# A change to a kernel

A Trainium2 kernel in raw Bass. Each change is traced through the code before it is run; then its result is given, and at the end why.

## The inputs

From the reference program:

~~~python
kernel_name = 'mk_xattn_ffn_d2_seqx_r4_b32a1e'
~~~

The reference program's inputs, by name, type and shape:

~~~text
x: float32 [32, 128, 256]
ctx_1024: float32 [32, 128, 256]
mask_BxSxS2_ik1: int32 [32, 128, 128]
L0_ffn_w_gate: float32 [768, 256]
L0_ffn_w_up: float32 [768, 256]
L0_ffn_w_down: float32 [256, 768]
L1_xattn_Wq: float32 [256, 1024]
L1_xattn_bq: float32 [1024]
L1_xattn_Wk: float32 [256, 1024]
L1_xattn_bk: float32 [1024]
L1_xattn_Wv: float32 [256, 1024]
L1_xattn_bv: float32 [1024]
L1_xattn_Wo: float32 [1024, 256]
L1_xattn_bo: float32 [256]
L1_xattn_ln_gamma: float32 [256]
L1_xattn_ln_beta: float32 [256]
L1_ffn_W1: float32 [8, 256, 1024]
L1_ffn_b1: float32 [8, 1024]
L1_ffn_W2: float32 [8, 1024, 256]
L1_ffn_b2: float32 [8, 256]
L1_ffn_Wr: float32 [256, 8]
L1_ffn_br: float32 [8]
~~~

## The kernel

This version passes the check below. Parts that the changes do not touch are left out, as marked.

~~~python
from contextlib import ExitStack
from itertools import product
from math import prod
import concourse.bass as bass
from concourse import mybir
ALU = mybir.AluOpType
ACT = mybir.ActivationFunctionType
BF16 = mybir.dt.bfloat16
AX_X = mybir.AxisListType.X
F32 = mybir.dt.float32
F32R = mybir.dt.float32r
F16 = mybir.dt.float16
# ... lines 13 to 43 left out
def attention0(nc, ident, ident_loaded, eye, weights, yT, ymax, x, ctx, ctx_blocks, mask_t, x1_dram, gateT, b1T, b1T_dram, w2_dram):
# ... lines 45 to 49 left out
    with ExitStack() as ctx_stack:
# ... lines 51 to 83 left out
        mv1 = sb("mv1", [P, 2, 2])
        eps = sb("eps", [P, 1])
        var1 = sb("var1", [P, 2, 1])
        rstd1 = sb("rstd1", [P, 2, 1])
        y = sb("y", [P, 2, D])
        ps_score = psum("ps_score", [P, 2, HALF, P])
        ps_probT = psum("ps_probT", [P, 2, HB, P])
        ps_qy = psum("ps_qy", [P, 2, ND, P])
        ps_out = psum("ps_out", [P, BANK])
        out_heads = ps_out[:].rearrange("p (h w) -> p h w", w=VW)
        x_loaded = [sem(f"x_loaded{c}") for c in range(5)]
        v_loaded = [sem(f"v_loaded{c}") for c in range(4)]
        mask_loaded = sem("mask_loaded")
        keys_loaded = [sem(f"keys_loaded{s}") for s in range(2)]
        x1_stored = sem("x1_stored")
        keys_zero = sem("keys_zero")
        consts = sem("consts")
        mask_ready = sem("mask_ready")
        v_ready = sem("v_ready")
        outT_ready = sem("outT_ready")
        out_turned = sem("out_turned")
        stats0_done = sem("stats0_done")
        mv0_done = sem("mv0_done")
        var0_done = sem("var0_done")
        rstd0_done = sem("rstd0_done")
        q_centred = sem("q_centred")
        q_in_ready = sem("q_in_ready")
        qy_done = sem("qy_done")
        qT_ready = sem("qT_ready")
        yT_ready = sem("yT_ready")
        scores_done = sem("scores_done")
        max_done = sem("max_done")
        shifted = sem("shifted")
        exp_done = sem("exp_done")
        probT_done = sem("probT_done")
        probT_ready = sem("probT_ready")
        out_done = sem("out_done")
        inv_done = sem("inv_done")
        out_read = sem("out_read")
        x1_ready = sem("x1_ready")
        stats1_done = sem("stats1_done")
        mv1_done = sem("mv1_done")
        var1_done = sem("var1_done")
        rstd1_done = sem("rstd1_done")
        y_ready = sem("y_ready")
        y_max_done = sem("y_max_done")
        PAIR_DMAS = HALF
        NQ = NH // HB
        COLS = FF * D // P
        PIECES = COLS // P
        GROUPS = PIECES // HB
        w_up, upT = weights
        w_sb = sb("w", [P, COLS])
        w_blocks = w_sb[:].rearrange("p (n k) -> p n k", k=BLOCK)
        w_rounded = probT[:].rearrange("p q h k -> p (q h k)").bitcast(I16)[:, 0:COLS].rearrange("p (n k) -> p n k", k=BLOCK)
        w_scale = sb("w_scale", [P, COLS // BLOCK])
        w_inv = sb("w_inv", [P, COLS // BLOCK])
        w_banks = ps_score[:].rearrange("p a (b h) k -> p (a b) (h k)", h=HB)
        PIECE = 4 * D * 4
        x_at, v_at = top, top + NB * D * 4
        behind = top + (NF * NB * P + NF * NB * P // 2) * 4
        assert nc.sbuf_base <= behind - PIECE
        places = [x_at + i * PIECE for i in (0, 1, 2, 3)] + [v_at + i * PIECE for i in (0, 4)] + [x_at + i * PIECE for i in (4, 5)]\
            + [v_at + i * PIECE for i in (1, 2, 3)] + [behind + i * PIECE for i in (-1, 0, 1)] + [v_at + i * PIECE for i in (5, 6)]
        w2 = [nc.alloc_sbuf_tensor_at(f"a_w2_{i}", [P, 4, D], F32, offset=at) for i, at in enumerate(places)]
        w2_loaded = sem("w2_loaded")
        b1_loaded = sem("b1_loaded")
        relu_b1_ready = sem("relu_b1_ready")
        idle_part = sem("idle_part")
        w_loaded = sem("w_loaded")
        w_done = sem("w_done")
        w_turned = sem("w_turned")
        ahead_done = sem("ahead_done")
        X_PARTS = ((0, 2), (2, 8), (8, 16), (16, 24), (24, 32))
        def load_first_keys(engine, pair, slot, heads):
            engine.wait_ge(keys_zero, slot + 1)
# ... lines 160 to 166 stand in the diff
                    for j in range(HALF):
                        rows = slice(HD0 * j, HD0 * (j + 1))
                        for_j = keys[rows, slot, :, j % 2, :, :]
                        sp.dma_start(for_j, ctx_blocks[pair, j]).then_inc(keys_loaded[slot], 16)
                def load_x(c):
                    part = slice(*X_PARTS[c])
                    sp.dma_start(x_sb[:, part, :], x[part].rearrange("b t d -> t b d")).then_inc(x_loaded[c], 16)
                def load_v(c):
                    part = slice(8 * c, 8 * (c + 1))
                    sp.dma_start(v_raw[:, part, :], ctx[part].rearrange("b t d -> t b d")).then_inc(v_loaded[c], 16)
                def load_mask(c):
                    if c >= 1:
                        sp.wait_ge(mask_ready, c)
                    sp.dma_start(mask_int[:], mask_t[:, 8 * c:8 * (c + 1), :]).then_inc(mask_loaded, 16)
                load_x(0)
                sp.dma_start(ident[:], eye).then_inc(ident_loaded, 16)
                sp.dma_start(w_sb[:].rearrange("p (o i) -> p o i", i=D), w_up.rearrange("(o p) i -> p o i", p=P)).then_inc(w_loaded, 16)
                load_mask(0)
                load_first_keys(sp, 0, 0, range(0, HALF, 2))
                load_x(1)
                load_v(0)
                load_first_keys(sp, 1, 1, range(HALF))
                for c in range(2, 5):
                    load_x(c)
                    if c < 4:
                        load_mask(c - 1)
                def store_x1(b):
                    sp.wait_ge(x1_ready, b + 1)
                    sp.dma_start(x1_dram[b], x_sb[:, b, :]).then_inc(x1_stored, 16)
                def step(b, u, pair):
                    if u % 2 == 1 and inside(b, 0, NB - 5):
                        sp.wait_ge(scores_done, b + 1)
                        load_keys(pair + 2, u // 2)
                    if inside(b, 2, NB + 1):
                        store_x1(b - 2)
                def load_w2(pieces):
                    for i in pieces:
                        g, f = divmod(i, FB)
                        for j in range(4):
                            sp.dma_start(w2[i][:, j, :], w2_dram[4 * g + j][:, f, :]).then_inc(w2_loaded, 16)
                for b in range(UN):
                    step(b, b, b // 2)
                    if b == 1:
                        load_mask(3)
                        sp.dma_start(b1T[:], b1T_dram).then_inc(b1_loaded, 16)
                        load_v(1)
                    if b == 3:
                        load_v(2)
                        load_v(3)
                with sp.Fori(1, 5) as i:
                    for u in range(UN):
                        step(UN * i + u, u, 2 * i + u // 2)
                for b in range(20, NB + 2):
                    step(b, b % UN, b // 2)
                    if b == 22:
                        sp.wait_ge(x1_stored, 16 * 16)
                        sp.wait_ge(v_ready, 20)
                        load_w2((0, 1, 2, 3, 4, 5))
                    if b == 24:
                        load_w2((8, 9, 10, 11, 12, 13))
                    if b == 30:
                        sp.wait_ge(x1_stored, 16 * 24)
                        sp.wait_ge(v_ready, 28)
                        load_w2((6, 7, 14, 15))
                sp.wait_ge(x1_stored, 16 * NB)
                sp.wait_ge(w2_loaded, 64 * 2 * FB)
            @block.gpsimd
            def _(pool):
                def values(b, s):
                    if inside(b, 2, NB - 1):
                        pool.wait_ge(out_done, NQ * (b - 1))
                    src = v_raw[:, b, :].rearrange("p (h w) -> p h w", w=HD0)
                    pool.tensor_copy(v_ones[:, s, :, 0:HD0], src).then_inc(v_ready, 1)
                for slot in range(2):
                    pool.memset(keys[:, slot], 0.0).then_inc(keys_zero, 1)
                pool.memset(power[:], -0.5).then_inc(consts, 1)
# ... lines 243 to 316 left out
            @block.tensor
# ... lines 318 to 431 left out
            @block.vector
# ... lines 433 to 538 left out
            @block.scalar
# ... lines 540 to 603 left out
def feed_forward0(nc, ident, yT, ymax, upT, gateT, downT, w_gate, w_down, x1_dram, x2_dram, mv2, rstd2, b1T, w2,
# ... lines 605 to 614 left out
    with ExitStack() as stack:
# ... lines 616 to 673 left out
        power = sb("power", [P, NB])
        ps = stack.enter_context(nc.psum_tensor("b_ps", [P, 8, BANK], F32))
        consts = sem("consts")
        part_max = sem("part_max")
        max_turned = sem("max_turned")
        max_spread = sem("max_spread")
        all_max = sem("all_max")
        scalars = sem("scalars")
        scale_ready = sem("scale_ready")
        w_high = sem("w_high")
        w_ready = sem("w_ready")
        y_rounded = sem("y_rounded")
        y_high = sem("y_high")
        y_ready = sem("y_ready")
        product_done = sem("product_done")
        copied = sem("copied")
        max_done = sem("max_done")
        up_ready = sem("up_ready")
        sig_done = sem("sig_done")
        sig_rounded = sem("sig_rounded")
        silu_done = sem("silu_done")
        silu_quant = sem("silu_quant")
        inner_done = sem("inner_done")
        inner_rounded = sem("inner_rounded")
        inner_high = sem("inner_high")
        inner_ready = sem("inner_ready")
        down_done = sem("down_done")
        bk_loaded = sem("bk_loaded")
        raw_loaded = [sem(f"raw_loaded{s}") for s in range(2)]
        split_high = sem("split_high")
        split_ready = sem("split_ready")
        split_stored = [sem(f"split_stored{s}") for s in range(2)]
        gate_loaded = sem("gate_loaded")
        gate_quantised = sem("gate_quantised")
        gate_turned = sem("gate_turned")
        gate_copied = sem("gate_copied")
        down_loaded = sem("down_loaded")
        down_quantised = sem("down_quantised")
        down_turned = sem("down_turned")
        down_copied = sem("down_copied")
        w_loaded, ctx_loaded, (wv_high_loaded, wv_low_loaded) = pool_loaded
        block_done = sem("block_done")
        block_copied = sem("block_copied")
        block_stored = [sem(f"block_stored{n}") for n in range(NO)]
        quant_ready = sem("quant_ready")
        idle_part = sem("idle_part")
        idle_ready = sem("idle_ready")
        idle_stored = sem("idle_stored")
        wq_loaded = sem("wq_loaded")
        x1_loaded = [sem(f"x1_loaded{s}") for s in range(4)]
        x2_ready = sem("x2_ready")
        wq_high_done = sem("wq_high_done")
        ahead_loaded = sem("ahead_loaded")
        stats_done = sem("stats_done")
        mv_done = sem("mv_done")
        var_done = sem("var_done")
        rstd_done = sem("rstd_done")
        Y, UP, GATE, SILU, INNER = range(5)
        TILES = CH // P
        FB = FE // P
        ITEMS = 4 + NC
        BLOCKS = KEY_BLKS
        KEYS = BLOCKS * NC
        ALL = 2 * KEYS
        BANKS = 7
        DOWN_BANK = 3
        FIRST_TILES = 2
        assert (2 * KEY_BLKS * NC - BANKS + 6 + 2) % BANKS == DOWN_BANK
        PIECES = ND * FF // P
        GROUPS = PIECES // 4
        TURN_FROM = ALL - 8
        WK, CONTEXT, WV = 0, 2, 2 + NC
        def bank(n):
            return (n + 6 + (2 if n >= TURN_FROM else 0)) % BANKS
        def turned_bank(g):
# ... lines 749 to 755 stand in the diff
                    if inside(t, 4, NB - 1):
                        sp.wait_ge(x2_ready, t - 3)
                    sp.dma_start(x1_sb[:, s, :], x1_dram[t]).then_inc(x1_loaded[s], 16)
                    if inside(t, 3, NB - 1):
                        store(t - 3, (s + 1) % 4)
                def store_idle(g):
                    for j in range(4):
                        sp.dma_start(idle_dram[4 * g + j:4 * g + j + 1], idle[g][32 * j:32 * j + 1]).then_inc(idle_stored, 16)
                def store(t, s):
                    sp.wait_ge(x2_ready, t + 1)
                    sp.dma_start(x2_dram[t], x2_sb[:, s, :]).then_inc(x2_stored[s], 16)
                def load_raw(k):
                    if k >= 2:
                        sp.wait_ge(split_ready, k - 1)
                    if k in (WK, WK + 1, WV, WV + 1):
                        src, first = (wk_dram, k - WK) if k < CONTEXT else (wv_dram, k - WV)
                    else:
                        src, first = ctx_t, k - CONTEXT
                    sp.dma_start(split_raw[:, k % 2].rearrange("p (k n) -> p k n", k=ND), src[:, :, first * CH:(first + 1) * CH])\
                      .then_inc(raw_loaded[k % 2], 16)
                def store_split(k):
                    sp.wait_ge(split_ready, k + 1)
                    sp.dma_start(split_dram[k], split[k % 2].bitcast(F32)).then_inc(split_stored[k % 2], 16)
                def store_block(n):
                    sp.wait_ge(block_copied, n + 1)
                    out = outs[n % NO]
                    if n < KEYS:
                        c, blk = divmod(n, BLOCKS)
                        sp.dma_start(keys_dram[2 * c:2 * c + 2, :, blk, :].rearrange("r p t -> p r t"),
                                     out[:].rearrange("p (r t) -> p r t", r=2)).then_inc(block_stored[n % NO], 16)
                    else:
                        c, rest = divmod(n - KEYS, BLOCKS)
                        h, t = divmod(rest, TILES)
                        sp.dma_start(values_dram[TILES * c + t][:, h * CH:(h + 1) * CH], out[:]).then_inc(block_stored[n % NO], 16)
                load_raw(0)
                load_raw(1)
                sp.dma_start(bk[:], bk_dram).then_inc(bk_loaded, 16)
                sp.dma_start(downT[:].rearrange("p k n -> p (k n)").rearrange("p (o i) -> p o i", i=FF),
                             w_down.rearrange("(o p) i -> p o i", p=P)).then_inc(down_loaded, 16)
                store_idle(0)
                sp.wait_ge(idle_part, 1)
                sp.dma_start(gate_raw[:].rearrange("p (o i) -> p o i", i=D), w_gate.rearrange("(o p) i -> p o i", p=P)).then_inc(gate_loaded, 16)
                sp.wait_ge(idle_ready, 1)
                store_idle(1)
                for k in range(ITEMS):
                    store_split(k)
                    if k + 2 < ITEMS:
                        load_raw(k + 2)
                for n in range(ALL):
                    store_block(n)
                sp.wait_ge(block_done, ALL)
                sp.dma_start(wq_raw[:], wq_dram).then_inc(wq_loaded, 16)
                for n in range(NO):
                    sp.wait_ge(block_stored[n], 16 * ((ALL + NO - 1 - n) // NO))
                for t in range(4):
                    step(t, t)
                with sp.Fori(1, NB // 4) as i:
                    for s in range(4):
                        step(4 * i + s, s)
                for t in range(NB - 3, NB):
                    store(t, t % 4)
                sp.wait_ge(wq_loaded, 16)
                sp.wait_ge(idle_stored, 128)
            @block.gpsimd
            def _(pool):
                def load_half(k, h):
                    pool.dma_start(w_parts[:, h].rearrange("p a k n -> p a (k n)"), split_dram[k].bitcast(F32R)).then_inc(w_loaded[h], 16)
                def load_part(turn, a):
                    pool.dma_start(ctx_parts[turn % 2][a][:].rearrange("p k n -> p (k n)"), split_dram[CONTEXT + turn % NC][:, a, :].bitcast(F32R))\
                        .then_inc(ctx_loaded[turn % 2], 16)
                def load_contexts(first, end):
                    for turn in range(first, end):
                        if turn >= 2:
                            pool.wait_ge(block_done, BLOCKS * (turn - 1))
                        load_part(turn, 0)
                        load_part(turn, 1)
                def maximum(n):
                    pool.wait_ge(part_max, n + 1)
                    pool.partition_all_reduce(one[:, 1, :], one[:, 0, :], P, bass.bass_isa.ReduceOp.max).then_inc(all_max, 1)
                pool.memset(power[:], -0.5).then_inc(consts, 1)
                pool.wait_ge(consts, 1)
                pool.partition_all_reduce(one[:, 6, :], power[:, 0:1], P, bass.bass_isa.ReduceOp.max).then_inc(all_max, 1)
                for semaphore in finished:
                    pool.sem_clear(semaphore)
                maximum(UP)
                for s in range(2):
                    pool.wait_ge(split_stored[s], 16 * ITEMS // 2)
                load_part(0, 0)
                pool.wait_ge(y_ready, 2 * NC)
                load_half(WK, 0)
                load_half(WK + 1, 1)
                pool.wait_ge(product_done, (2 * NC - 1) * NF)
                load_part(0, 1)
                pool.wait_ge(product_done, 2 * NC * NF)
                load_contexts(1, 2)
                pool.dma_start(wv_high[:].rearrange("p k n -> p (k n)"), split_dram[WV][:, 0, :].bitcast(F32R)).then_inc(wv_high_loaded, 16)
                maximum(GATE)
                load_contexts(2, 9)
                pool.wait_ge(block_done, KEYS - 4)
                pool.dma_start(w_parts[:, 0, 1].rearrange("p k n -> p (k n)"), split_dram[WV][:, 1, :].bitcast(F32R)).then_inc(wv_low_loaded, 16)
                maximum(SILU)
                pool.wait_ge(block_done, KEYS)
                load_half(WV + 1, 1)
                load_contexts(9, 16)
                maximum(INNER)
                pool.wait_ge(consts, 1)
                for n, (first, end) in enumerate(((0, NB - 2 * TILES), (NB - 2 * TILES, NB - TILES))):
                    pool.wait_ge(mv_done, end)
                    part = slice(first, end)
                    pool.tensor_scalar(var2[:, part], mv2[:, part, 1], EPS, None, ALU.add).then_inc(var_done, 1)
                    pool.wait_ge(var_done, n + 1)
                    pool.tensor_tensor(rstd2[:, part], var2[:, part], power[:, part], ALU.pow).then_inc(rstd_done, 1)
            @block.tensor
            def _(pe):
                for j in range(4):
                    pe.matmul(ps[32 * j:32 * (j + 1), 7, 0:D], b1T[:, 4 + j, 0:1].to_broadcast([P, 32]), w2[0][:, j, :],
                              start=True, stop=False)
                pe.wait_ge(part_max, 1)
                pe.transpose(ps[0:1, 6, 0:P], one[:, 0, :], ident[:]).then_inc(max_turned, 1)
                pe.wait_ge(max_spread, 1)
                pe.transpose(ps[:, 6, P:P + 1], max_row, ident[0:1, 0:1]).then_inc(max_turned, 1)
                for f in range(1, FB):
                    for j in range(4):
                        last = pe.matmul(ps[32 * j:32 * (j + 1), 7, 0:D], b1T[:, 4 + j, f:f + 1].to_broadcast([P, 32]), w2[f][:, j, :],
                                         start=False, stop=(f == FB - 1))
                last.then_inc(idle_part, 1)
                def turn(flat, g, dst, columns):
                    for q in range(4):
                        k, o = divmod(4 * g + q, PIECES // (columns // P))
                        piece = (o * (columns // P) + k) * P
                        last = pe.transpose(ps[:, dst, q * P:(q + 1) * P], flat[:, piece:piece + P], ident[:])
                    return last
                def turn_gate(g, dst):
                    if g == 0:
                        pe.wait_ge(gate_quantised, 6)
                    if g == 1:
                        pe.wait_ge(idle_ready, 1)
                    if g == 2:
                        pe.wait_ge(gate_copied, 1)
                    turn(gate_raw, g, dst, D).then_inc(gate_turned, 1)
                def turn_down(g):
                    if g == 0:
                        pe.wait_ge(down_quantised, 12)
                    else:
                        pe.wait_ge(block_copied, TURN_FROM + g - BANKS)
                    turn(downT[:].rearrange("p k n -> p (k n)"), g, turned_bank(g), FF).then_inc(down_turned, 1)
                for m, factor in enumerate((up_parts, gate_parts)):
                    def chunk(c, s):
                        pe.wait_ge(y_ready, c + NC * m + 1)
                        for f in range(NF):
                            n = NF * (c + NC * m) + f
                            if inside(n, NF, 2 * NC * NF):
                                pe.wait_ge(copied, n - NF + 1)
                            first = isinstance(c, int) and (m, c) == (0, 0)
                            for j, (k, (a, b)) in enumerate(product(range(ND), PARTS)):
                                y_part = y_first[:, b, k, :] if first else y_parts[:, s, b, k, :]
                                last = pe.matmul(ps[:, f, :], factor[a][:, k, f * P:(f + 1) * P], y_part,
                                                 start=(j == 0), stop=(j == ND * len(PARTS) - 1))
                            last.then_inc(product_done, 1)
                    pe.wait_ge(w_ready, m + 1)
                    for c in range(4 if m == 0 else 2):
                        chunk(c, c % 2)
                    if m == 0:
                        turn_gate(0, 6)
                        turn_gate(1, 7)
                        chunk(4, 0)
                        turn_gate(2, 6)
                        for c in range(5, NC):
                            chunk(c, c % 2)
                    else:
                        with pe.Fori(1, NC // 2) as i:
                            for s in range(2):
                                chunk(2 * i + s, s)
                def bank_free(n):
                    if n == 0:
                        pe.wait_ge(gate_copied, GROUPS)
                    elif n < BANKS:
                        pe.wait_ge(copied, (2 * NC - 1) * NF + n)
                    elif n < TURN_FROM:
                        pe.wait_ge(block_copied, n - BANKS + 1)
                    elif n < TURN_FROM + BANKS - 2:
                        pe.wait_ge(block_copied, n - BANKS + 3)
                    elif n < TURN_FROM + BANKS:
                        pe.wait_ge(down_copied, GROUPS)
                    else:
                        pe.wait_ge(block_copied, n - BANKS + 1)
                def key_block(n):
                    c, blk = divmod(n, BLOCKS)
                    h, column = divmod(blk * P, CH)
                    if c == 0 and column == 0:
# ... lines 946 to 998 left out
            @block.scalar
# ... lines 1000 to 1144 left out
            @block.vector
# ... lines 1146 to 1368 left out
def attention1(nc, ident, mv2, rstd2, logits, wq_address, ahead, ahead_at, w, keys_dram, values_dram, x2_dram, x2_stored, zx_dram, finished):
# ... lines 1370 to 1373 left out
    with ExitStack() as stack:
# ... lines 1375 to 1415 left out
        z, x3 = zx[:, :, 0:D], zx[:, :, D:2 * D]
        stats_3 = sb("stats_3", [P, 2, 6])
        mv_3 = sb("mv_3", [P, 2, 2])
        var_3 = sb("var_3", [P, 2, 1])
        rstd_3 = sb("rstd_3", [P, 2, 1])
        zT = sb("zT", [P, 2, ND, P])
        ps_score = psum("ps_score", [P, 2, HB, P])
        ps_probT = psum("ps_probT", [P, 2, HB, P])
        ps_out = psum("ps_out", [P, HB, P])
        ps_proj = psum("ps_proj", [P, 2, BANK])
        ps_aux = psum("ps_aux", [P, BANK])
        w_rounded = sem("w_rounded")
        w_split = sem("w_split")
        xnT_rounded = sem("xnT_rounded")
        attnT_rounded = sem("attnT_rounded")
        late_deviation = sem("late_deviation")
        late_variance = sem("late_variance")
        values_loaded = [sem(f"values_loaded{s}") for s in range(4)]
        bq_scaled = sem("bq_scaled")
        bo_added = sem("bo_added")
        bo_rounded = sem("bo_rounded")
        bo_split = sem("bo_split")
        bo_ready = sem("bo_ready")
        ones_ready = sem("ones_ready")
        bias_turned = sem("bias_turned")
        keys_loaded = [sem(f"keys_loaded{s}") for s in range(2)]
        x2_loaded = [sem(f"x2_loaded{s}") for s in range(RING)]
        zx_stored = [sem(f"zx_stored{s}") for s in range(4)]
        consts = sem("consts")
        xn_ready = sem("xn_ready")
        xnT_done = sem("xnT_done")
        xnT_ready = sem("xnT_ready")
        proj_done = sem("proj_done")
        q_ready = sem("q_ready")
        scores_done = sem("scores_done")
        max_done = sem("max_done")
        prob_ready = sem("prob_ready")
        exp_done = sem("exp_done")
        probT_done = sem("probT_done")
        probT_ready = sem("probT_ready")
        out_done = sem("out_done")
        inv_done = sem("inv_done")
        attnT_ready = sem("attnT_ready")
        output_done = sem("output_done")
        proj_ready = sem("proj_ready")
        x2_beta_ready = sem("x2_beta_ready")
        stats_o_done = sem("stats_o_done")
        mv_o_done = sem("mv_o_done")
        var_o_done = sem("var_o_done")
        rstd_o_done = sem("rstd_o_done")
        scaled_done = sem("scaled_done")
        x3_ready = sem("x3_ready")
        stats_3_done = sem("stats_3_done")
        mv_3_done = sem("mv_3_done")
        var_3_done = sem("var_3_done")
        rstd_3_done = sem("rstd_3_done")
        z_ready = sem("z_ready")
        zT_done = sem("zT_done")
        zT_ready = sem("zT_ready")
        logits_done = sem("logits_done")
        logits_read = sem("logits_read")
        projects = (-2, NB - 3)
        SPLIT_WO = -3
        def uses(t, turn):
            return t // 4 + 1 if isinstance(t, int) else turn
        def run_steps(engine, step, first=FIRST, last=LAST):
            for b in range(first, RING):
                step(b, b % RING, None)
            with engine.Fori(1, NB // RING - 1) as i:
                turn_of_ring[0] = i
                for w in range(RING):
                    step(RING * i + w, w, 2 * i + w // 4)
            for b in range(NB - RING, last + 1):
                step(b, b % RING, None)
        def ring_uses(b, w, i, ahead):
            if i is None:
# ... lines 1492 to 1498 stand in the diff
                    if inside(t, RING, NB - 1):
                        sp.wait_ge(x3_ready, t - RING + 1)
                    sp.dma_start(x2[:, w, :], x2_dram[t]).then_inc(x2_loaded[w], 16)
                def load_values(t, s):
                    if inside(t, 4, NB - 1):
                        sp.wait_ge(out_done, 2 * (t - 3))
                    sp.dma_start(values[s].rearrange("p h w -> p (h w)"), values_dram[t]).then_inc(values_loaded[s], 16)
                def step(b, w, i):
                    u = w % 4
                    if inside(b, 2, NB - 7):
                        load_x2(b + 6, (w + 6) % RING)
                    if inside(b, 2, NB - 3):
                        load_values(b + 2, (u + 2) % 4)
                    if u % 2 == 0 and inside(b, 2, NB - 3):
                        sp.wait_ge(scores_done, 2 * b)
                        load_keys(b // 2 + 1 if isinstance(b, int) else 4 * turn_of_ring[0] + w // 2 + 1, (u // 2 + 1) % 2)
                    if inside(b, 4, NB + 3):
                        sp.wait_ge(z_ready, b - 3)
                        sp.dma_start(zx_dram[b - 4], zx[:, u, :]).then_inc(zx_stored[u], 16)
                def load_keys(pair, s):
                    sp.dma_start(kT[:, s], keys_dram[pair]).then_inc(keys_loaded[s], 16)
                load_keys(1, 1)
                for t in range(1, 4):
                    load_values(t, t)
                for s in range(4):
                    sp.wait_ge(x2_stored[s], 16 * NB // 4)
                run_steps(sp, step, 0)
                for s in range(4):
                    sp.wait_ge(zx_stored[s], 16 * NB // 4)
            @block.gpsimd
            def _(pool):
                pool.memset(power[:], -0.5).then_inc(consts, 1)
                pool.memset(eps[:], EPS).then_inc(consts, 1)
                for semaphore in finished:
                    pool.sem_clear(semaphore)
                pool.wait_ge(consts, 2)
                late = slice(NB - 4, NB)
                pool.tensor_scalar(rstd2[:, late], mv2[:, late, 1], EPS, None, ALU.add).then_inc(late_variance, 1)
                pool.wait_ge(late_variance, 1)
                pool.tensor_tensor(rstd2[:, late], rstd2[:, late], power[:].to_broadcast([P, 4]), ALU.pow).then_inc(late_deviation, 1)
                def residual(t, w):
                    pool.wait_ge(xn_ready, t + 1)
                    pool.tensor_tensor(x2[:, w, :], x2[:, w, :], beta[:], ALU.add).then_inc(x2_beta_ready, 1)
                def inverse_deviation(t, s, var, mv, rstd, mv_done, var_done, rstd_done):
                    pool.wait_ge(mv_done, t + 1)
                    pool.tensor_tensor(var[:, s], mv[:, s, 1:2], eps[:], ALU.add).then_inc(var_done, 1)
                    pool.wait_ge(var_done, t + 1)
                    pool.tensor_tensor(rstd[:, s], var[:, s], power[:], ALU.pow).then_inc(rstd_done, 1)
                def step(b, w, i):
                    if inside(b, 0, NB - 1):
                        residual(b, w)
                    if inside(b, 2, NB + 1):
                        inverse_deviation(b - 2, w % 2, var_3, mv_3, rstd_3, mv_3_done, var_3_done, rstd_3_done)
                    if inside(b, 1, NB):
                        inverse_deviation(b - 1, (w + 1) % 2, var_o, mv_o, rstd_o, mv_o_done, var_o_done, rstd_o_done)
                run_steps(pool, step, 0, NB + 1)
            @block.tensor
            def _(pe):
                def scores(b, u, g, i):
                    s, tok = u // 2, slice((u % 2) * P, (u % 2 + 1) * P)
                    if g == 0 and u % 2 == 0:
                        pe.wait_ge(q_ready, BLKS // 2 * (b + 2))
                        loads = (b // 4 if isinstance(b, int) else i) + s
                        if not isinstance(loads, int) or loads:
                            pe.wait_ge(keys_loaded[s], 16 * loads)
                    if inside(b, 1, NB) or g == 1:
                        pe.wait_ge(exp_done, NU * b + 2 * g)
                    for j, r in product(range(HB), range(2)):
                        blk, rows = HB * g + j, slice(r * KD, (r + 1) * KD)
                        last = pe.matmul(ps_score[:, r, j, :], qT[rows, s, blk, tok], kT[rows, s, blk, tok],
                                         start=True, stop=True)
                    last.then_inc(scores_done, 1)
                def transposes(b, n):
                    pe.wait_ge(prob_ready, NU * b + n + 1)
                    if inside(b, 1, NB) or n >= 2:
# ... lines 1574 to 1686 left out
            @block.vector
# ... lines 1688 to 1812 left out
            @block.scalar
# ... lines 1814 to 1888 left out
def experts(nc, ident, logits, idle_dram, w, zx_dram, out):
    FB = FE // P
    TOKENS = NB * P
    with ExitStack() as stack:
# ... lines 1893 to 1906 left out
        before = sb("before", [P, P], BF16)
# ... lines 1908 to 1933 left out
        totals = sb("totals", [P, NE])
        tiles = sb("tiles", [P, NE])
        tile_end = sb("tile_end", [P, NE])
        base = sb("base", [P, NE])
        slot_f = sb("slot_f", [P, NB])
        slot = sb("slot", [P, NB], I32)
        slot_tile = sb("slot_tile", [P, NB], I32)
        slot_row = sb("slot_row", [P, NB], I32)
        slot_tile_f = sb("slot_tile_f", [P, NB], BF16)
        slot_row_f = sb("slot_row_f", [P, NB], BF16)
        token_iota = sb("token_iota", [P, 1], I32)
        token_no = sb("token_no", [P, 1])
        slot_token = sb("slot_token", [P, NT])
        tile_expert_f = sb("tile_expert_f", [P, NT])
        tile_expert = sb("tile_expert", [P, NT], I32)
        no_token = sb("no_token", [P, NT])
        ids = sb("ids", [P, NT], I32)
        zx_ids = sb("zx_ids", [P, NS], I32)
        out_ids = sb("out_ids", [P, NS], I32)
        zx = sb("zx", [P, NS, 2 * D])
        zT = sb("zT", [P, NS, ND, P])
        res = sb("res", [P, NS, D])
        at_tile = w1_tile[:].rearrange("p c k f -> p (c k f)").bitcast(BF16)[:, 0:NB * 2 * NT]\
            .rearrange("p (t n j) -> p t n j", n=2, j=NT)
        ps_count = psum("ps_count", [P, BANK])
        ps_rank = psum("ps_rank", [P, BANK])
        ps_hT = psum("ps_hT", [P, FB, P])
        ps_y = psum("ps_y", [P, BANK])
        ps_zT = psum("ps_zT", [P, BANK])
        ps_ids = psum("ps_ids", [P, BANK])
        ps_other = (ps_hT[:].rearrange("p f t -> p (f t)").rearrange("p (e d) -> p e d", d=D),
                    ps_y[:].rearrange("p (e d) -> p e d", d=D), ps_zT[:].rearrange("p (e d) -> p e d", d=D))
        sums = [bank[:, e, :] for bank in ps_other for e in range(bank.shape[1])]
        assert len(sums) == NE
        weights_loaded = [sem(f"weights_loaded{e}") for e in range(NE)]
        experts_loaded = sem("experts_loaded")
        bias_loaded = sem("bias_loaded")
        consts = sem("consts")
        chain = sem("chain")
        onehot_ready = sem("onehot_ready")
        counted = sem("counted")
        ranked = sem("ranked")
        at_tile_ready = sem("at_tile_ready")
        at_row_ready = sem("at_row_ready")
        tokens_placed = sem("tokens_placed")
        ids_ready = sem("ids_ready")
        tile_expert_ready = sem("tile_expert_ready")
        zx_gathered = [sem(f"zx_gathered{s}") for s in range(NS)]
        z_turned = sem("z_turned")
        zx_ids_ready = sem("zx_ids_ready")
        out_ids_ready = sem("out_ids_ready")
        zT_ready = sem("zT_ready")
        w1_ready = sem("w1_ready")
        h_done = sem("h_done")
        h_ready = sem("h_ready")
        h_high = sem("h_high")
        hT_ready = sem("hT_ready")
        w2_high = sem("w2_high")
        w2_ready = sem("w2_ready")
        w2_used = sem("w2_used")
        all_but_ready = sem("all_but_ready")
        summed = sem("summed")
        hot_ready = sem("hot_ready")
        tokens_ready = sem("tokens_ready")
        other_ready = sem("other_ready")
        residual_taken = sem("residual_taken")
        res_ready = sem("res_ready")
        out_stored = [sem(f"out_stored{s}") for s in range(NS)]
        def run_tiles(engine, step, last=NT - 1):
            for j in range(2 * NS):
                step(j, j % NS, j // NS)
            with engine.Fori(2, NT // NS - 1) as i:
                for s in range(NS):
                    step(NS * i + s, s, i)
            for j in range(NT - NS, last + 1):
# ... lines 2009 to 2015 stand in the diff
                    sp.dma_start(dst, src).then_inc(bias_loaded, 16)
                def load(e):
                    sp.dma_start(w1[:, e], w["w1"][e]).then_inc(weights_loaded[e], 16)
                    sp.dma_start(w2[:, e], w["w2"][e]).then_inc(weights_loaded[e], 16)
                for e in range(EARLY):
                    load(e)
                for e in range(NE):
                    sp.wait_ge(weights_loaded[e], 32)
                    sp.sem_inc(experts_loaded, 1)
                    if EARLY - 1 <= e < NE - 1:
                        sp.wait_ge(zx_gathered[1], 16)
                        load(e + 1)
            @block.gpsimd
            def _(pool):
                pool.iota(iota[:], pattern=[[1, P]], base=0, channel_multiplier=0).then_inc(consts, 1)
                pool.wait_ge(consts, 1)
                pool.tensor_copy(numbers[:], iota[:]).then_inc(consts, 1)
                pool.wait_ge(consts, 2)
                pool.tensor_scalar(reverse[:], numbers[:, 0:NE], -1.0, float(NE), ALU.mult, ALU.add).then_inc(consts, 1)
                pool.memset(ones[:], 1.0).then_inc(consts, 1)
                pool.memset(before[:], 1.0).then_inc(consts, 1)
                pool.iota(token_iota[:], pattern=[[1, 1]], base=1, channel_multiplier=1).then_inc(consts, 1)
                pool.wait_ge(consts, 6)
                pool.affine_select(out=before[:], in_=before[:], compare_op=ALU.is_gt, fill=0.0, base=0,
                                   pattern=[[1, P]], channel_multiplier=-1).then_inc(consts, 1)
                pool.tensor_scalar(starts[:], numbers[:, 0:NB], float(P), None, ALU.mult).then_inc(consts, 1)
                pool.tensor_copy(token_no[:], token_iota[:]).then_inc(consts, 1)
                pool.tensor_copy(numbers16[:], iota[:]).then_inc(consts, 1)
                pool.memset(zx[:], 0.0).then_inc(consts, 1)
                pool.wait_ge(consts, 11)
                pool.tensor_scalar(all_but[:], ident[0:2 * NE, 0:NE], -1.0, 1.0, ALU.mult, ALU.add).then_inc(all_but_ready, 1)
                last_token = pool.to_reg(TOKENS - 1)
                def held(value):
                    return value if isinstance(value, int) else pool.to_reg(value)
                def copy_zx_ids(j, s, i):
                    uses = held(16 * i)
                    if inside(j, NS, NT - 1):
                        pool.wait_ge(zx_gathered[s], uses)
                    pool.tensor_copy(zx_ids[:, s:s + 1], ids[:, bass.ds(j, 1)]).then_inc(zx_ids_ready, 1)
                def copy_out_ids(j, s, i):
                    uses = held(16 * i)
                    if inside(j, NS, NT - 1):
                        pool.wait_ge(out_stored[s], uses)
                    pool.tensor_copy(out_ids[:, s:s + 1], ids[:, bass.ds(j, 1)]).then_inc(out_ids_ready, 1)
                def gather(j, s):
                    ready, back = held(j + 1), held(j - NS + 1)
                    pool.wait_ge(ids_ready, 1)
                    if inside(j, NS, NT - 1):
                        pool.wait_ge(z_turned, back)
                        pool.wait_ge(residual_taken, back)
                    pool.wait_ge(zx_ids_ready, ready)
                    index = bass.IndirectOffsetOnAxis(zx_ids[:, s:s + 1].bitcast(U32), 0)
                    pool.indirect_dma_start(zx[:, s, :], None, zx_dram, index, bounds_check=last_token, oob_is_err=False)\
                        .then_inc(zx_gathered[s], 16)
                def scatter(j, s):
                    ready = held(j + 1)
                    pool.wait_ge(ids_ready, 1)
                    pool.wait_ge(out_ids_ready, ready)
                    pool.wait_ge(res_ready, ready)
                    index = bass.IndirectOffsetOnAxis(out_ids[:, s:s + 1].bitcast(U32), 0)
                    pool.indirect_dma_start(out, index, res[:, s, :], None, bounds_check=last_token, oob_is_err=False)\
                        .then_inc(out_stored[s], 16)
                def step(j, s, i):
                    if inside(j, 0, NT - NS):
                        copy_zx_ids(j + 2, (s + 2) % NS, i if s == 0 else i + 1)
                    if inside(j, 2, NT + 1):
                        copy_out_ids(j - 2, (s + 1) % NS, i if s == 2 else i - 1)
                    if inside(j, 0, NT - NS):
                        gather(j + 2, (s + 2) % NS)
                    if inside(j, 2, NT + 1):
                        scatter(j - 2, (s + 1) % NS)
                pool.wait_ge(ids_ready, 1)
                for j in range(2):
                    copy_zx_ids(j, j, 0)
                    gather(j, j)
# ... lines 2091 to 2093 left out
            @block.tensor
# ... lines 2095 to 2158 left out
            @block.vector
# ... lines 2160 to 2272 left out
            @block.scalar
# ... lines 2274 to 2412 left out
~~~

## The check

Each version is built for the chip and then run in the instruction-level simulator with its race detector on. The run must end, and the outputs must be finite and agree with the reference within bounds. A version can fail by a data race, a semaphore race, a deadlock, NaN or inf, wrong values, a read of memory that it has not written, or a refusal by the build. The simulator fills memory that was never written with NaN and refuses most reads of bytes that still belong to an earlier tile.

## Change 1, to the kernel above

~~~diff
--- before.py
+++ after.py
@@ -160,7 +160,7 @@
             for j in heads:
                 rows = slice(HD0 * j, HD0 * (j + 1))
                 engine.dma_start(keys[rows, slot, :, j % 2, :, :], ctx_blocks[pair, j]).then_inc(keys_loaded[slot], 16)
-        with nc.Block() as block:
+        with nc.Block(no_gpsimd_drain=True) as block:
             @block.sync
             def _(sp):
                 def load_keys(pair, slot):
@@ -749,7 +749,7 @@
             return 7 if g == 0 else (TURN_FROM + 5 + g) % BANKS
         def items_after(c):
             return (range(0, 1), range(1, 2), range(2, 3), range(3, 5), range(5, 7), range(7, 8), range(8, 10), range(10, 12))[c]
-        with nc.Block() as block:
+        with nc.Block(no_gpsimd_drain=True) as block:
             @block.sync
             def _(sp):
                 def step(t, s):
@@ -1492,7 +1492,7 @@
                 return (b + ahead) // RING + 1
             return turn_of_ring[0] + (w + ahead) // RING + 1
         turn_of_ring = [None]
-        with nc.Block() as block:
+        with nc.Block(no_gpsimd_drain=True) as block:
             @block.sync
             def _(sp):
                 def load_x2(t, w):
@@ -2009,7 +2009,7 @@
                 step(j, j % NS, j // NS)
         def expert_of(engine, j):
             return engine.value_load(tile_expert[0:1, bass.ds(j, 1)], min_val=0, max_val=NE - 1)
-        with nc.Block() as block:
+        with nc.Block(no_gpsimd_drain=True) as block:
             @block.sync
             def _(sp):
                 for dst, src in ((constant_rows[0:NE], idle_dram), (constant_rows[NE:2 * NE], w["b2"]), (b1T[:], w["b1T"])):
~~~

### Trace

1. Hunks in order.
   - Hunk 1: attention0's `nc.Block()` becomes `nc.Block(no_gpsimd_drain=True)`.
   - Hunk 2: the same for feed_forward0.
   - Hunk 3: the same for attention1.
   - Hunk 4: the same for experts.
   - No buffer, bank, shape, index, wait or increment in the bodies changes. Affected is how the Pool queue closes each block: Pool DMAs, Pool compute writes and Pool increments still open at the end.

2. What may be open. By its name, the flag drops a drain on gpsimd at block exit. The Trainium skill (PSUM page) states that a sequencer-only instruction's increment is no completion signal, while a drain waits for an idle engine. The question per block is which Pool work lacks an ordinary wait. Whether the closing barrier has a drain of its own is not printed.

3. attention0. `pool.tensor_copy(v_ones[:, s, :, 0:HD0], src).then_inc(v_ready, 1)` is counted: SP waits `v_ready` 20 and 28 before reusing v_raw. For value tiles above 28 the reader of v_ones must wait, in left-out lines. keys_zero is met by `engine.wait_ge(keys_zero, slot + 1)`. The rest of the Pool body (243 to 316) is left out.

4. feed_forward0, Pool DMAs. Every load carries ctx_loaded, w_loaded, wv_high_loaded or wv_low_loaded. Does one stay in flight at the end? The last are `load_half(WV + 1, 1)` and `load_contexts(9, 16)`, operands of the value blocks. SP waits `block_done` ALL and then the block_stored totals. Those matmuls consume the loaded parts, with their waits in left-out PE lines. The DMAs therefore land well before the exit, given operand waits without which the block would already race inside itself.

5. feed_forward0, Pool compute. The tail runs twice: `mv_done` NB - 2*TILES, var_done 1, pow, rstd_done 1; then `mv_done` NB - TILES, var_done 2, pow, rstd_done 2. The adds are closed by `pool.wait_ge(var_done, n + 1)`. The pow writes rstd2[:, part] and raises rstd_done, and no printed line waits on rstd_done. rstd2 is handed to attention1, where Pool computes only `late = slice(NB - 4, NB)`. The early columns are read by engines in left-out lines. Could such a read meet an unfinished pow? That needs three things at once: no rstd_done wait in the left-out vector and scalar bodies, no late wait in attention1, and a closing barrier that lets Pool through with engine work in flight. None of these is printed. This is the most exposed place.

6. sem_clear. In feed_forward0 Pool clears `finished` after `pool.wait_ge(consts, 1)` and the first all-reduce is issued; in attention1, after two memsets are issued. Could an old Pool increment land after the clear? For feed_forward0's list the last candidates are attention0's Pool results, consumed by other engines before they exit. For attention1's list the candidate is rstd_done 2, if it is in the list, and the answer is that of step 5. The clears sit in Pool's program order ahead of the next exit, and the block boundary remains.

7. attention1. Tail at b = NB+1: only `inverse_deviation(b - 2, ...)` runs, for tile NB-1. Its pow raises rstd_3_done, z needs rstd_3, and SP waits `z_ready` b - 3 = NB for b = NB+3, followed by zx_stored totals of 16*NB/4. The x2_beta_ready and rstd_o results feed x3 before z. Pool issues no DMA here. The final pow is finished before SP can leave, so this closes.

8. experts. Pool issues gathers and scatters. Gathers raise zx_gathered and are needed by the turns and residuals. The scatter to `out` raises out_stored; in the steps, reuse waits cover only tiles NS and later, so the last NS scatters need a final wait. Lines 2091 to 2093, after the two prologue gathers, are left out and hold Pool's end. There is room there for the run and a closing wait, but their text is unseen. The other queues' pattern is explicit: SP ends attention1 with `sp.wait_ge(zx_stored[s], 16 * NB // 4)` and feed_forward0 with `sp.wait_ge(idle_stored, 128)`.

9. Weighing. All visible Pool DMAs in feed_forward0 feed work ordered before the end, and attention1's Pool tail is closed by z_ready. Nothing can deadlock from dropping a drain, and no operand changes legality. The riskiest access is attention1's read of rstd2's early columns after the pow with rstd_done; no printed line closes it except the retained block boundary. If it were open, the result would be a data race. The printed code shows no certain fault, so the forecast is a pass with that reservation.

Verdict before the run: it passes the check (chance of passing: 73 in 100).

### Result

The version failed with a semaphore race.

~~~text
SemaphoreRace: Pool (I-7959) clears semaphore 225:b_rstd_done from 2 to 0 but is not ordered after these increments of it, which may then land after it:
  Pool (I-3765) (incremented it to 2)
~~~

## Trying a fix

Step 6, resting on step 5, names this candidate. Likely attention1's `pool.sem_clear(semaphore)` is I-7959 and feed_forward0's second pow is I-3765, raising b_rstd_done (225) to 2. Hunk 2 removed Pool's closing drain; Pool must wait for 2 before leaving. No other printed Pool tail shows this slip.

~~~diff
--- before.py
+++ after.py
@@ -866,4 +866,5 @@
                     pool.wait_ge(var_done, n + 1)
                     pool.tensor_tensor(rstd2[:, part], var2[:, part], power[:, part], ALU.pow).then_inc(rstd_done, 1)
+                pool.wait_ge(rstd_done, 2)
             @block.tensor
             def _(pe):
~~~

The loop raises rstd_done once per pass, two in all, so the wait for 2 is met and orders both increments, and both writes of rstd2, before attention1's clear. It cannot deadlock, since it waits only on Pool's own earlier work. The remaining risk is a Pool tail in left-out lines of attention0 or experts, that this failure hid. That risk looks small. Chance of passing: 86 in 100.

The patched version passed the check.

The run confirms that one wait on Pool closes the reported race and that no second fault lay behind it in the simulator; the patched version was not run on a chip. The patch cures the fault. It gives up only Pool's leaving `feed_forward0` before its last pow completes; all four hunks stay, though no run tested one alone. "Hunk 2 removed Pool's closing drain" rests on the flag's name and these results. That I-7959 is attention1's clear stays inferred, since the contents of `finished` are not printed.

## Why change 1 failed

The rule is the message's: a clear must be ordered after every earlier increment of its semaphore. The default Block, by the flag's name and these runs, supplied that order by draining Pool. On a chip the order is missing too, and if the clear is attention1's, Pool's printed lines put only two memsets, perhaps other clears and the block boundary between the two; whether a late increment really occurs was not run.

The trace in hindsight. Step 6 went wrong. It asked the right question, named "rstd_done 2, if it is in the list", and closed with "The clears sit in Pool's program order ahead of the next exit, and the block boundary remains." Program order on Pool was taken as completion order, and the boundary was assumed to keep what the flag removes.

Step 5 saw the unwaited pow but followed only the data in `rstd2`, so the only failure that step 9 named was a data race. Step 6's one candidate for attention1's list was the right one, but it took its answer from step 5, which weighed reads of `rstd2` and not the clear. The printed lines were enough to raise the doubt: each trip's waits, on `mv_done` and `var_done`, come before its pow.

Step 8 left the last scatters open; the patched version keeps that code and passes the simulator. Step 7's chain through `z_ready` is printed on SP's side; that z waits for `rstd_3_done` stands in left-out lines.

To carry over. When a block's Pool drain is removed, list the Pool increments that may still be open at its end, and check that each is ordered before any later `sem_clear` of its semaphore, as well as checking the data it guards, since Pool program order is not completion order.
